# A change to a kernel

A Trainium2 kernel in raw Bass. Each change is traced through the code before it is run; then its result is given, and at the end why.

## The inputs

From the reference program:

~~~python
kernel_name = 'mk_early_fusion_d2_tok_img512_r4_0c64f0'
~~~

The reference program's inputs, by name, type and shape:

~~~text
x: float32 [64, 3, 176, 208]
txt: float32 [64, 128, 128]
L0_tok_W: float32 [128, 768]
L0_tok_b: float32 [128]
L0_tok_cls_token: float32 [1, 1, 128]
L0_tok_pos_emb: float32 [1, 144, 1]
L0_attn_Wq: float32 [128, 128]
L0_attn_bq: float32 [128]
L0_attn_Wk: float32 [128, 128]
L0_attn_bk: float32 [128]
L0_attn_Wv: float32 [128, 128]
L0_attn_bv: float32 [128]
L0_attn_Wo: float32 [128, 128]
L0_attn_bo: float32 [128]
L0_attn_gamma: float32 [128]
L0_attn_beta: float32 [128]
L0_ffn_Wr: float32 [8, 128]
L0_ffn_br: float32 [8]
L0_ffn_W1: float32 [8, 128, 256]
L0_ffn_b1: float32 [8, 256]
L0_ffn_W2: float32 [8, 256, 128]
L0_ffn_b2: float32 [8, 128]
L1_attn_Wq: float32 [128, 128]
L1_attn_Wk: float32 [128, 128]
L1_attn_Wv: float32 [128, 128]
L1_attn_Wg: float32 [128, 8]
L1_attn_Wo: float32 [128, 128]
L1_attn_bo: float32 [128]
L1_ffn_Wg: float32 [128, 16]
L1_ffn_bg: float32 [16]
L1_ffn_We: float32 [16, 128, 128]
L1_ffn_be: float32 [16, 128]
~~~

## The kernel

This version passes the check below. Parts that the changes do not touch are left out, as marked.

~~~python
import concourse.bass as bass
from concourse import mybir
from contextlib import ExitStack
B = 64
D = 128
PATCHES = 143
LX = PATCHES + 1
TXT = 128
L = LX + TXT
KC = 768 // 128
H = 8
DH = D // H
T = L // H
HALF = L // 2
E1 = 8
HID = 256
E2 = 16
PHI = 2 * DH
FK = H * PHI
FW = 3 * FK + D
RT = -(-L // 3)
TILES = ((0, 0), (1, RT), (2, L - RT))
KT = ((0, RT), (RT, RT), (2 * RT, L - 2 * RT))
SUB = 32
# ... lines 25 to 31 stand in the diff
    def __init__(self, eng, s, per_round):
        self.eng, self.s, self.per_round, self.n, self.r = eng, s, per_round, 0, 0
    def start(self, r):
        self.n, self.r = 0, r
    def link(self, ins):
        self.n += 1
        ins.then_inc(self.s, 1)
        self.eng.wait_ge(self.s, self.r * self.per_round + self.n)
    def end(self):
        assert self.n == self.per_round, (self.n, self.per_round)
def known(b, least):
    return not isinstance(b, int) or b >= least
def images(nc, x, txt, tok_w, pos, vecs, wqkv, wo, wr, br, w1, w2, b2, wp, ident, tri, expert_rows, h2_d, feat_d):
# ... lines 45 to 47 left out
    AX = mybir.AxisListType
    ctx = ExitStack()
    with ctx:
# ... lines 51 to 61 left out
        w2_s = sb("w2_s", [128, E1, 2, D])
        b2_s = sb("b2_s", [E1, D])
        wp_s = sb("wp_s", [128, 3 * D + H])
        ident_s = sb("ident_s", [128, 128])
# ... lines 66 to 72 left out
        def vec(name):
            i = VECS.index(name)
            return vec_s[:, i:i + 1]
# ... lines 76 to 84 left out
        qkd = sb("qkd", [DH + 1, 3, H, L])
        vaug = sb("vaug", [RT, H, 3, DH + 1])
        nmx = sb("nmx", [RT, 2, 3])
# ... lines 88 to 104 left out
        gl = sb("gl", [128, 2, 2, L])
        hs = sb("hs", [128, 2, 2, L])
        h2 = sb("h2", [128, L])
        x3 = sb("x3", [128, L])
        relu = sb("relu", [RT, 3, 2, H, PHI])
        prod = sb("prod", [RT, 3, 2 * H, PHI])
        fsum = sb("fsum", [RT, 3, 2 * H])
        val = sb("val", [RT, 3, H, DH])
        bta = sb("bta", [RT, 3, H])
        feat = sb("feat", [RT, 3, FW])
        P = ctx.enter_context(nc.psum_tensor("P1", [128, 8, 512], f32))
# ... lines 116 to 136 left out
        v_tr = sem("v_tr")
        vaug_ready = sem("vaug_ready")
        s_mm = sem("s_mm")
        max_ready = sem("max_ready")
        max_tr = sem("max_tr")
        max_row = sem("max_row")
# ... lines 143 to 160 left out
        up_mm = sem("up_mm")
        gelu_done = sem("gelu_done")
        bc_mm = sem("bc_mm")
        hs_ready = sem("hs_ready")
        down_mm = sem("down_mm")
        h2_ready = sem("h2_ready")
        h2_stored = sem("h2_stored")
        proj_mm = sem("proj_mm")
        proj_out = sem("proj_out")
        feat_ready = sem("feat_ready")
        feat_stored = sem("feat_stored")
        router_step = sem("router_step")
        feature_step = sem("feature_step")
        class Norm:
            def __init__(self, name, half):
# ... lines 176 to 183 left out
                self.bc_mm = sem(name + "_bc_mm")
                self.ready = sem(name + "_ready")
        ln1, lny, ln2, ln3 = Norm("ln1", 0), Norm("lny", 1), Norm("ln2", 1), Norm("ln3", 0)
        loads = [(tokw_s, tok_w), (vec_s, vecs), (wqkv_s, wqkv), (wo_s, wo), (wr_s, wr), (br_s, br), (w1_s, w1),
                 (w2_s, w2), (b2_s, b2), (wp_s, wp), (ident_s, ident), (tri_s, tri), (erow_s, expert_rows),
                 (pos_s, pos)]
# ... lines 190 to 204 stand in the diff
                return b if isinstance(b, int) else sp.snap(b)
            def load_x(b):
                sp.dma_start(xb[:, :, :], x[bass.ds(b, 1)].rearrange("o p c n -> p (o c) n")).then_inc(x_in, 16)
            def load_txt(b, p):
                sp.dma_start(h0[:, p, LX:L], txt[bass.ds(b, 1)].rearrange("o p n -> p (o n)")).then_inc(txt_in, 16)
            def relayout(a, s):
                for j in range(H):
                    sp.dma_start(qkd[1:DH + 1, a, :, j * T:(j + 1) * T],
# ... lines 213 to 220 stand in the diff
                    if start and known(i, 1):
                        if tail:
                            sp.wait_ge(h1_ready, i)
                        load_txt(ahead, 1 - p)
                    if heads:
                        if tail and not start:
                            sp.wait_ge(h1_ready, i)
                        sp.wait_ge(ctx_out, (i + 1) * H)
                        sp.dma_start(ctx_d.rearrange("j d n -> d j n"), ctxu[:, :, :]).then_inc(ctx_stored, 16)
# ... lines 230 to 235 stand in the diff
                        sp.wait_ge(v_out, i + 2)
                        sp.dma_start(qkv_d.rearrange("j d n -> (j d) n"),
                                     qkvT[:, :, :].rearrange("p a n -> p (a n)")).then_inc(qkv_stored, 16)
                        sp.wait_ge(qkv_stored, (i + 2) * 16)
# ... lines 240 to 251 stand in the diff
                          .then_inc(h2_stored, 16)
            for dst, src in loads:
                sp.dma_start(dst[:], src).then_inc(consts_in, 16)
# ... lines 255 to 268 left out
            sp.wait_ge(h2_stored, B * 16)
            sp.wait_ge(feat_stored, B * 48)
        @block.tensor
        def _(pe):
            mm = nc.tensor.matmul
            def mean(n, src):
                mm(P[:, 6, 0:L], mean_w[:, :], src, start=True, stop=True).then_inc(n.mean_mm, 1)
# ... lines 276 to 280 left out
            def spread(n, b):
                pe.wait_ge(n.diag_ready, b + 1)
                for t, s in TILES:
                    last = mm(P[:, 7, s:s + RT], ones_s[0:RT, :], diag[:, n.half, t, :], start=True, stop=True)
                last.then_inc(n.bc_mm, 1)
            def begin(k, b, p):
                if k == 0:
                    pe.wait_ge(x_in, (b + 1) * 16)
                    for c in range(KC):
                        last = mm(P[:, 6, 0:PATCHES], tokw_s[:, c, :], xb[:, c, :], start=(c == 0), stop=(c == KC - 1))
                    last.then_inc(tok_mm, 1)
                elif k == 1:
                    pe.wait_ge(h0_ready, b + 1)
                    pe.wait_ge(txt_in, (b + 1) * 16)
# ... lines 295 to 353 stand in the diff
                    last.then_inc(comb_tr, 1)
            def scores(b, h):
                for a in range(2):
                    for t, (k0, nk) in enumerate(KT):
                        last = mm(P[0:nk, a, t * HALF:(t + 1) * HALF], qkd[:, 0, h, k0:k0 + nk],
                                  qkd[:, 1, h, a * HALF:(a + 1) * HALF], start=True, stop=True)
                last.then_inc(s_mm, 1)
            def shifted(b, h):
                pe.wait_ge(max_row, b * H + h + 1)
                if h:
                    pe.wait_ge(probs, b * H + h)
                for a in range(2):
                    for t, (k0, nk) in enumerate(KT):
                        last = mm(P[0:nk, 2 + a, t * HALF:(t + 1) * HALF], qkd[:, 1, h, k0:k0 + nk],
                                  qkd[:, 0, h, a * HALF:(a + 1) * HALF], start=True, stop=True)
                last.then_inc(st_mm, 1)
            def values(b, h):
                pe.wait_ge(probs, b * H + h + 1)
                if h:
                    pe.wait_ge(ctx_out, b * H + h)
                for t, (k0, nk) in enumerate(KT):
                    last = mm(P[0:DH + 1, 4, 0:L], vaug[0:nk, h, t, :], pT[0:nk, h % 2, t, :],
                              start=(t == 0), stop=(t == 2))
                last.then_inc(pv_mm, 1)
            def up(b, e):
                if e >= 2:
                    pe.wait_ge(gelu_done, b * 2 * E1 + 2 * (e - 1))
                for k in range(2):
# ... lines 382 to 390 stand in the diff
                        pe.wait_ge(k_in, (i + 1) * 16 * H)
                        pe.wait_ge(v_in, (i + 1) * 16 * H)
                        if known(i, 2):
                            pe.wait_ge(h2_ready, i - 1)
                        scores(i, 0)
                        for h in range(H):
                            for t, (k0, nk) in enumerate(KT):
                                c = (h * 3 + t) * (DH + 1)
# ... lines 399 to 423 stand in the diff
                        values(i, H - 1)
                    if experts:
                        up(i - 1, 0)
                        pe.wait_ge(combT_ready, i)
                        if heads:
                            pe.wait_ge(ctx_out, (i + 1) * H)
                        mm(P[:, 5, 0:L], b2_s[:, :], combT[:, :], start=True, stop=False)
                    for e in range(E1):
# ... lines 432 to 455 stand in the diff
        @block.gpsimd
        def _(pool):
            pool.memset(zero_row[:, :], 0.0).then_inc(zeros_set, 1)
            pool.memset(qkd[0:1, 0, :, :], 0.0).then_inc(row_cleared, 1)
            pool.wait_ge(zeros_set, 1)
            zeros = zero_row[:, :].unsqueeze(1).to_broadcast([1, H, L])
            with pool.Fori(0, B - 1) as b:
                pool.wait_ge(st_mm, (b + 1) * H)
                nc.gpsimd.tensor_tensor(qkd[0:1, 0, :, :], zeros, zeros, ALU.add).then_inc(row_cleared, 1)
        @block.scalar
        def _(act):
            A = nc.scalar.activation
            def squares(n, b):
                act.wait_ge(n.centred, b + 1)
                A(sq[:, n.half, :], xc[:, n.half, :], ACT.Square).then_inc(n.squared, 1)
            def deviation(n, b):
                act.wait_ge(n.var_mm, b + 1)
                A(sd[:, n.half, :], P[0:RT, 7, 0:3], ACT.Sqrt, bias=eps_s[0:RT, :]).then_inc(n.sd_ready, 1)
            def begin(k, b):
                if k == 1:
# ... lines 476 to 487 stand in the diff
                act.wait_ge(proj_mm, b * 3 + t + 1)
                src = P[0:RT, 6 + t % 2, :]
                kq = src[:, 0:2 * D].rearrange("p (a h d) -> p a h d", a=2, h=H)
# ... lines 491 to 525 stand in the diff
                act.wait_ge(pv_mm, b * H + h + 1)
                if h == 0 and known(b, 1):
# ... lines 528 to 544 stand in the diff
                              P[0:RT, 2:4, 0:3 * HALF].rearrange("p a (t c) -> p a t c", t=3),
                              ACT.Exp, scale=DH ** -0.5).then_inc(probs, 1)
                        if tail:
# ... lines 548 to 561 stand in the diff
                            if project:
# ... lines 563 to 569 stand in the diff
        def _(dve):
            V = nc.vector
            mid = Chain(dve, router_step, ROUTER_STEPS)
            mem = Chain(dve, feature_step, FEATURE_STEPS)
            def centre(n, src, b):
                dve.wait_ge(n.mean_mm, b + 1)
                V.tensor_tensor(xc[:, n.half, :], src, P[:, 6, 0:L], ALU.subtract).then_inc(n.centred, 1)
            def invert(n, b):
                dve.wait_ge(n.sd_ready, b + 1)
                V.reciprocal(rstd[:, n.half, :], sd[:, n.half, :]).then_inc(n.rstd_ready, 1)
                dve.wait_ge(n.rstd_ready, b + 1)
                V.tensor_tensor(diag[:, n.half, :, :], ident_s[0:RT, 0:RT].unsqueeze(1).to_broadcast([RT, 3, RT]),
                                rstd[:, n.half, :].unsqueeze(2).to_broadcast([RT, 3, RT]), ALU.mult)\
                 .then_inc(n.diag_ready, 1)
            def scaled(n, dst, b):
                dve.wait_ge(n.bc_mm, b + 1)
                V.tensor_tensor(dst, xc[:, n.half, :], P[:, 7, 0:L], ALU.mult).then_inc(n.ready, 1)
            def begin(k, b, p):
                if k == 0:
                    dve.wait_ge(tok_mm, b + 1)
                    V.tensor_tensor(h0[:, p, 1:LX], P[:, 6, 0:PATCHES], pos_s[:, 1:LX], ALU.add).then_inc(h0_ready, 1)
                elif k == 1:
# ... lines 592 to 636 stand in the diff
            def middle(k, b, p):
                if k == 0:
                    mid.start(b)
                    dve.wait_ge(den_in, (b + 1) * 16)
                    mid.link(V.reciprocal(den[:, :], den[:, :]))
                    dve.wait_ge(cfm_in, (b + 1) * 16)
                    V.tensor_tensor(cfm[:, :], cfm[:, :], den[:, :], ALU.mult).then_inc(cfm_ready, 1)
                elif k == 1:
                    dve.wait_ge(wo_mm, b + 1)
                    V.scalar_tensor_tensor(y1[:, :], P[:, 6, 0:L], vec("bo"), xn1[:, p, :], ALU.add, ALU.add)\
                     .then_inc(y1_ready, 1)
# ... lines 648 to 675 stand in the diff
                    mid.link(V.tensor_tensor(ex[:, :, :], ex[:, :, :], r8[:, :].unsqueeze(2).to_broadcast([RT, 3, E1]),
                                             ALU.mult))
                    mine = ex[:, :, :].unsqueeze(3).to_broadcast([RT, 3, E1, E1])
                    other = ex[:, :, :].unsqueeze(2).to_broadcast([RT, 3, E1, E1])
                    mid.link(V.tensor_tensor(cmp1[:, :, :, :], other, mine, ALU.is_gt))
                    mid.link(V.tensor_tensor(cmp2[:, :, :, :], other, mine, ALU.is_equal))
                    mid.link(V.tensor_tensor(cmp2[:, :, :, :], cmp2[:, :, :, :],
                                             tri_s[0:RT, :, :].unsqueeze(1).to_broadcast([RT, 3, E1, E1]), ALU.mult))
                    mid.link(V.tensor_tensor(cmp1[:, :, :, :], cmp1[:, :, :, :], cmp2[:, :, :, :], ALU.add))
                    mid.link(V.tensor_reduce(rank[:, :, :], cmp1[:, :, :, :], AX.X, ALU.add))
# ... lines 686 to 723 stand in the diff
                            dve.wait_ge(h2_stored, (i - 1) * 16)
                        V.tensor_tensor(h2[:, :], h1[:, :], P[:, 5, 0:L], ALU.add).then_inc(h2_ready, 1)
            V.memset(mean_w[:, :], 1.0 / D).then_inc(consts_set, 1)
            V.memset(ones_s[:, :], 1.0).then_inc(consts_set, 1)
            V.memset(eps_s[:, :], 1e-5).then_inc(consts_set, 1)
            V.memset(qkd[0:1, 1:3, :, :], 1.0).then_inc(consts_set, 1)
            V.memset(P[:, :, :], 0.0).then_inc(consts_set, 1)
            dve.wait_ge(consts_in, 16 * len(loads))
            dve.wait_ge(consts_set, 5)
            V.tensor_scalar(pos_s[:, 1:LX], pos_s[:, 1:LX], vec("tok_b"), None, ALU.add).then_inc(pos_ready, 1)
            V.tensor_scalar(h0[:, :, 0:1], pos_s[:, 0:1].unsqueeze(1).to_broadcast([128, 2, 1]), vec("cls"), None,
# ... lines 735 to 741 stand in the diff
    f32 = mybir.dt.float32
    ALU = mybir.AluOpType
    ACT = mybir.ActivationFunctionType
    NSUB = -(-L // SUB)
    LAST = (L - SUB) // 2
    ctx = ExitStack()
    with ctx:
# ... lines 749 to 753 left out
        eye_s = sb("eye_s", [128, SUB, 4, SUB])
        mask_s = sb("mask_s", [128, B])
# ... lines 756 to 767 left out
        P = ctx.enter_context(nc.psum_tensor("P2", [128, 8, 512], f32))
# ... lines 769 to 800 left out
        def _(sp):
            def at(b):
                return b if isinstance(b, int) else sp.snap(b)
            def sub(n, p0):
                quads = [at(p0 + 4 * c) for c in range(QUADS)]
                for c in range(QUADS):
                    if c >= 2 or known(n, 1):
                        sp.wait_ge(kqt_ready, n * PAIRS + 4 * (c - 1))
                    for k in range(2):
                        sp.dma_start(kin[B * k:B * k + B, c % 2, :, :],
                                     feat_v[k][:, bass.ds(quads[c], 4), 0:3 * FK]).then_inc(k_loaded[c % 2], 16)
                if known(n, 1):
                    sp.wait_ge(r2_ready, n * QUADS)
                for k in range(2):
                    sp.dma_start(vin[B * k:B * k + B, :, :],
                                 feat_v[k][:, bass.ds(quads[0], PAIRS), 3 * FK:FW]).then_inc(v_loaded, 16)
# ... lines 817 to 829 left out
        def _(pe):
            mm = nc.tensor.matmul
# ... lines 832 to 950 left out
        def _(act):
            A = nc.scalar.activation
            def sub(n):
# ... lines 954 to 968 left out
                for i in range(0, 2 * NT, 2):
                    act.wait_ge(low_tr, n * 2 * NT + i + 1)
                    A(low[:, 4 * (i // 2):4 * (i // 2) + 4, 0:3:2, :],
                      P[:, 4 + i % 4, :].rearrange("p (t k s) -> p t k s", t=4, k=2)[:, :, :, 0:SUB],
                      ACT.Copy, scale=-1.0).then_inc(low_even, 1)
                for i in range(0, NT, 2):
                    act.wait_ge(inv_tr, n * NT + i + 1)
                    A(invT[:, :, 4 * i:4 * i + 4].rearrange("p q t -> p t q"),
                      P[:, 4 + i % 4, :].rearrange("p (t q) -> p t q", t=4), ACT.Copy).then_inc(invT_even, 1)
                def take_u1(c):
                    act.wait_ge(u1_mm, n * QUADS + c + 1)
                    A(u1[:, c % 2, :, :].rearrange("p a n -> p (a n)"), P[:, c % 2, :], ACT.Copy).then_inc(u1_ready, 1)
                def take_u2(c):
                    act.wait_ge(u2_mm, n * QUADS + c + 1)
                    A(u2[:, c % 2, :, :].rearrange("p a n -> p (a n)"), P[:, c % 2, :], ACT.Copy).then_inc(u2_ready, 1)
# ... lines 984 to 993 left out
        def _(dve):
            V = nc.vector
            chain = Chain(dve, solve_step, SOLVE_STEPS)
            def sub(n):
# ... lines 998 to 1006 left out
                for i in range(1, 2 * NT, 2):
                    dve.wait_ge(low_tr, n * 2 * NT + i + 1)
                    V.tensor_scalar(low[:, 4 * (i // 2):4 * (i // 2) + 4, 1:4:2, :],
                                    P[:, 4 + i % 4, :].rearrange("p (t k s) -> p t k s", t=4, k=2)[:, :, :, SUB:B],
                                    -1.0, None, ALU.mult).then_inc(low_odd, 1)
# ... lines 1012 to 1014 left out
                for s in range(SUB - 1):
# ... lines 1016 to 1019 left out
                    ins = V.tensor_tensor(inv[:, below, :, 0:s + 1], inv[:, below, :, 0:s + 1],
# ... lines 1021 to 1050 left out
def experts_out(nc, read_d, h2_d, vecs, wo1, wg, bg, we, be, ident, expert_numbers, out):
# ... lines 1052 to 1055 left out
    AX = mybir.AxisListType
    R = B // GRP
    ctx = ExitStack()
    with ctx:
# ... lines 1060 to 1096 left out
        P = ctx.enter_context(nc.psum_tensor("P3", [128, 8, 512], f32))
# ... lines 1098 to 1131 left out
        def _(sp):
            def at(b):
                return b if isinstance(b, int) else sp.snap(b)
# ... lines 1135 to 1139 left out
            def load_h2(first):
                sp.dma_start(h2[:, :, :], h2_d[bass.ds(first, GRP)].rearrange("o p n -> p o n")).then_inc(h2_in, 16)
# ... lines 1142 to 1145 left out
            for dst, src in loads:
                sp.dma_start(dst[:], src).then_inc(consts3_in, 16)
# ... lines 1148 to 1160 left out
        def _(pe):
            mm = nc.tensor.matmul
            def group(r):
# ... lines 1164 to 1170 left out
                for u in range(GRP):
                    pe.wait_ge(rf_ready, r * GRP + u + 1)
                    mm(P[:, 2 * u, 0:L], wo1_s[:, :], rf[:, u, :], start=True, stop=True).then_inc(wo1_mm, 1)
                for u in range(GRP):
                    pe.wait_ge(h3_ready, r * GRP + u + 1)
                    mm(P[:, 2 * u, 0:L], mean3[:, :], h3[:, u, :], start=True, stop=True).then_inc(mean_mm, 1)
# ... lines 1177 to 1191 left out
                mm(P[:, 3, 0:GRP], ones3[0:1, :], gate[:, :], start=True, stop=True).then_inc(gate_mm, 1)
                for u in range(GRP):
                    pe.wait_ge(wsel_ready, r * GRP + u + 1)
                    mm(P[:, 2 * u, 0:L], wsel[:, u, :], x4[:, u, :], start=True, stop=True).then_inc(y_mm, 1)
# ... lines 1196 to 1201 left out
        def _(act):
            A = nc.scalar.activation
            def group(r):
                for u in range(GRP):
                    act.wait_ge(read_tr, r * GRP + u + 1)
                    A(rf[:, u, :], P[:, 2 * u, 0:L], ACT.Copy).then_inc(rf_ready, 1)
                for u in range(GRP):
                    act.wait_ge(centred, r * GRP + u + 1)
                    A(sq[:, u, :], xc[:, u, :], ACT.Square).then_inc(squared, 1)
                for u in range(GRP):
                    act.wait_ge(var_mm, r * GRP + u + 1)
                    A(sd[:, u, :], P[0:RT, 2 * u + 1, 0:3], ACT.Sqrt, bias=eps3[0:RT, :]).then_inc(sd_ready, 1)
                act.wait_ge(sc_ready, r + 1)
                A(sc[:, :, :], sc[:, :, :], ACT.Exp).then_inc(sc_exp, 1)
                act.wait_ge(gate_mm, r + 1)
                A(gcol[:, :], P[:, 3, 0:GRP], ACT.Copy).then_inc(gcol_ready, 1)
                for u in range(GRP):
                    e = act.value_load(best[0:1, u:u + 1], min_val=0, max_val=E2 - 1)
                    act.wait_ge(gcol_ready, r + 1)
                    A(wsel[:, u, :], we_s[:, bass.ds(e * D, D)], ACT.Copy, scale=gcol[:, u:u + 1]).then_inc(wsel_ready, 1)
                    A(bsel[:, u:u + 1], be_s[:, bass.ds(e, 1)], ACT.Copy, scale=gcol[:, u:u + 1]).then_inc(bsel_ready, 1)
# ... lines 1223 to 1228 left out
        def _(dve):
            V = nc.vector
            chain = Chain(dve, gate_step, GATE_STEPS)
            def group(r):
# ... lines 1233 to 1242 left out
                for u in range(GRP):
                    dve.wait_ge(sd_ready, r * GRP + u + 1)
                    V.reciprocal(rstd[:, u, :], sd[:, u, :]).then_inc(rstd_ready, 1)
# ... lines 1246 to 1249 left out
                for u in range(GRP):
                    dve.wait_ge(spread_mm, r * GRP + u + 1)
                    V.tensor_tensor(x4[:, u, :], xc[:, u, :], P[:, 2 * u + 1, 0:L], ALU.mult).then_inc(x4_ready, 1)
                dve.wait_ge(x4_ready, (r + 1) * GRP)
                V.tensor_reduce(msum[:, :], x4[:, :, :], AX.X, ALU.add).then_inc(msum_ready, GRP)
# ... lines 1255 to 1281 left out
            V.memset(mean3[:, :], 1.0 / D).then_inc(consts3_set, 1)
# ... lines 1283 to 1288 left out
def early_fusion(nc, x, txt, tok_w, pos, vecs, wqkv, wo, wr, br, w1, w2, b2, wp, wo1, wg, bg, we, be,
# ... lines 1290 to 1292 left out
    feat_d = nc.dram_tensor("feat_d", [B, L, FW], f32).ap()
# ... lines 1294 to 1344 left out
~~~

## The check

Each version is built for the chip and then run in the instruction-level simulator with its race detector on. The run must end, and the outputs must be finite and agree with the reference within bounds. A version can fail by a data race, a semaphore race, a deadlock, NaN or inf, wrong values, a read of memory that it has not written, or a refusal by the build. The simulator fills memory that was never written with NaN and refuses most reads of bytes that still belong to an earlier tile.

## Change 1, to the kernel above

~~~diff
--- before.py
+++ after.py
@@ -25,7 +25,7 @@
 PAIRS = 16
 QUADS = PAIRS // 4
 GRP = 4
-ROUTER_STEPS, FEATURE_STEPS, SOLVE_STEPS, GATE_STEPS = 11, 10, 2 * (SUB - 1), 10
+ROUTER_STEPS, FEATURE_STEPS, SOLVE_STEPS, GATE_STEPS = 11, 11, 2 * (SUB - 1), 10
 VECS = ("tok_b", "cls", "bq", "bk", "bv", "bo", "gamma", "beta", "bo1") + tuple(f"b1_{i}" for i in range(2 * E1))
 NV = len(VECS)
 class Chain:
@@ -190,15 +190,18 @@
         NSET = 6
         block = ctx.enter_context(nc.Block())
         def schedule(round_):
-            round_(0, 0, tail=False, experts=False, project=False)
-            round_(1, 1, project=False)
-            round_(2, 0)
-            with round_.eng.Fori(3, B - 2, 2) as i:
+            round_(0, 0, with_features=False, tail=False, experts=False, project=False)
+            round_(1, 1, with_features=False, project=False)
+            round_(2, 0, with_features=False)
+            round_(3, 1)
+            round_(4, 0)
+            with round_.eng.Fori(5, B - 2, 2) as i:
                 round_(i, 1)
                 round_(i + 1, 0)
             round_(B - 1, 1, start=False)
             round_(B, 0, heads=False, start=False)
             round_(B + 1, 1, heads=False, start=False, tail=False, experts=False)
+            round_(B + 2, 0, heads=False, start=False, tail=False, experts=False, project=False)
         @block.sync
         def _(sp):
             def at(b):
@@ -213,8 +216,9 @@
                                  qkv_d[j, :, a * L:(a + 1) * L].rearrange("d (h t) -> d h t", h=H)).then_inc(s, 16)
             class Round:
                 eng = sp
-                def __call__(self, i, p, heads=True, tail=True, experts=True, start=True, project=True):
-                    ahead, behind, last = at(i + 1), at(i - 1), at(i - 2)
+                def __call__(self, i, p, with_features=True, heads=True, tail=True, experts=True, start=True,
+                             project=True):
+                    ahead, behind, last = at(i + 1), at(i - 1), at(i - 3)
                     if start:
                         sp.wait_ge(tok_mm, i + 1)
                         load_x(ahead)
@@ -230,6 +234,12 @@
                         sp.wait_ge(ctx_stored, (i + 1) * 16)
                         sp.dma_start(cfm[:, :], ctx_d[:, 1:DH + 1, :]).then_inc(cfm_in, 16)
                         sp.dma_start(den[:, :], ctx_d[:, 0:1, :].to_broadcast([H, DH, L])).then_inc(den_in, 16)
+                    if with_features:
+                        sp.wait_ge(feat_ready, i - 2)
+                        for t, s in TILES:
+                            r = 2 * RT - s if t == 2 else 0
+                            sp.dma_start(feat_d[bass.ds(last, 1), s + r:s + RT, :].rearrange("o p n -> (o p) n"),
+                                         feat[r:RT, t, :]).then_inc(feat_stored, 16)
                     if start:
                         sp.wait_ge(q_out, i + 2)
                         sp.wait_ge(k_out, i + 2)
@@ -240,12 +250,6 @@
                         relayout(0, q_in)
                         relayout(1, k_in)
                         relayout(2, v_in)
-                    if project:
-                        sp.wait_ge(feat_ready, i - 1)
-                        for t, s in TILES:
-                            r = 2 * RT - s if t == 2 else 0
-                            sp.dma_start(feat_d[bass.ds(last, 1), s + r:s + RT, :].rearrange("o p n -> (o p) n"),
-                                         feat[r:RT, t, :]).then_inc(feat_stored, 16)
                     if experts:
                         sp.wait_ge(h2_ready, i)
                         sp.dma_start(h2_d[bass.ds(behind, 1)].rearrange("o p n -> p (o n)"), h2[:, :])\
@@ -295,59 +299,61 @@
                     mean(ln1, h0[:, p, :])
                 elif k == 2:
                     variance(ln1, b)
-                elif k == 3:
+                elif k == 4:
                     spread(ln1, b)
-                elif k == 4:
+                elif k == 5:
                     pe.wait_ge(ln1.ready, b + 1)
                     mm(P[:, 6, 0:L], wqkv_s[:, 0, :], xn1[:, p, :], start=True, stop=True).then_inc(q_mm, 1)
                     mm(P[:, 7, 0:L], wqkv_s[:, 1, :], xn1[:, p, :], start=True, stop=True).then_inc(k_mm, 1)
-                elif k == 5:
+                elif k == 6:
                     pe.wait_ge(q_out, b + 1)
                     mm(P[:, 6, 0:L], wqkv_s[:, 2, :], xn1[:, p, :], start=True, stop=True).then_inc(v_mm, 1)
             def finish(k, b, after_begin):
-                if k == 6:
+                if k == 7:
                     pe.wait_ge(h2_ready, b + 1)
                     if after_begin:
                         pe.wait_ge(v_out, b + 4)
                     mean(ln3, h2[:, :])
-                elif k == 7:
+                elif k == 8:
                     if after_begin:
                         pe.wait_ge(k_out, b + 4)
                     variance(ln3, b)
-                elif k == 8:
+                elif k == 10:
                     spread(ln3, b)
-                elif k == 9:
+                elif k == 11:
                     pe.wait_ge(ln3.ready, b + 1)
                     for t in range(2):
                         mm(P[0:RT, 6 + t, 0:3 * D + H], x3[:, t * RT:(t + 1) * RT], wp_s[:, :],
                            start=True, stop=True).then_inc(proj_mm, 1)
-                elif k == 10:
+                elif k == 12:
                     pe.wait_ge(proj_out, b * 3 + 1)
                     mm(P[0:RT, 6, 0:3 * D + H], x3[:, L - RT:L], wp_s[:, :], start=True, stop=True).then_inc(proj_mm, 1)
             def middle(k, b):
                 if k == 1:
                     pe.wait_ge(cfm_ready, b + 1)
+                    if known(b, 2):
+                        pe.wait_ge(proj_out, (b - 1) * 3)
                     mm(P[:, 6, 0:L], wo_s[:, :], cfm[:, :], start=True, stop=True).then_inc(wo_mm, 1)
                 elif k == 2:
                     pe.wait_ge(y1_ready, b + 1)
                     mean(lny, y1[:, :])
                 elif k == 3:
                     variance(lny, b)
-                elif k == 4:
+                elif k == 5:
                     spread(lny, b)
-                elif k == 6:
+                elif k == 8:
                     pe.wait_ge(h1_ready, b + 1)
                     mean(ln2, h1[:, :])
-                elif k == 7:
+                elif k == 9:
                     variance(ln2, b)
-                elif k == 8:
+                elif k == 11:
                     spread(ln2, b)
-                elif k == 9:
+                elif k == 12:
                     pe.wait_ge(ln2.ready, b + 1)
                     for t, s in TILES:
                         last = mm(P[0:RT, 7, t * E1:(t + 1) * E1], x2[:, s:s + RT], wr_s[:, :], start=True, stop=True)
                     last.then_inc(router_mm, 1)
-                elif k == 12:
+                elif k == 15:
                     pe.wait_ge(comb_ready, b + 1)
                     for t, s in TILES:
                         last = nc.tensor.transpose(P[0:E1, 6, s:s + RT], comb[:, t, :], ident_s[0:RT, 0:RT])
@@ -382,9 +388,23 @@
                     last = mm(P[:, 2 * (e % 2) + k, 0:L], w1_s[:, e, k * D:(k + 1) * D], x2[:, :],
                               start=True, stop=True)
                 last.then_inc(up_mm, 1)
+            def down(b, e):
+                pe.wait_ge(hs_ready, b * E1 + e + 1)
+                for k in range(2):
+                    last = mm(P[:, 5, 0:L], w2_s[:, e, k, :], hs[:, e % 2, k, :],
+                              start=False, stop=(e == E1 - 1 and k == 1))
+                last.then_inc(down_mm, 1)
+            def maxima(b, h):
+                pe.wait_ge(max_ready, b * H + h + 1)
+                if h:
+                    pe.wait_ge(max_row, b * H + h)
+                for t, (k0, nk) in enumerate(KT):
+                    last = nc.tensor.transpose(P[0:1, 5, k0:k0 + nk], nmx[0:nk, h % 2, t:t + 1], ident_s[0:nk, 0:nk])
+                last.then_inc(max_tr, 1)
             class Round:
                 eng = pe
-                def __call__(self, i, p, heads=True, tail=True, experts=True, start=True, project=True):
+                def __call__(self, i, p, with_features=True, heads=True, tail=True, experts=True, start=True,
+                             project=True):
                     if heads:
                         pe.wait_ge(row_cleared, i + 1)
                         pe.wait_ge(q_in, (i + 1) * 16 * H)
@@ -399,25 +419,19 @@
                                 last = nc.tensor.transpose(P[0:nk, 5, c:c + DH + 1], qkd[:, 2, h, k0:k0 + nk],
                                                            ident_s[0:DH + 1, 0:DH + 1])
                         last.then_inc(v_tr, 1)
+                        pe.wait_ge(vaug_ready, i + 1)
+                        maxima(i, 0)
                     for h in range(H):
-                        if heads:
-                            pe.wait_ge(max_ready, i * H + h + 1)
-                            if h == 0:
-                                pe.wait_ge(vaug_ready, i + 1)
-                            else:
-                                pe.wait_ge(max_row, i * H + h)
-                            for t, (k0, nk) in enumerate(KT):
-                                last = nc.tensor.transpose(P[0:1, 5, k0:k0 + nk], nmx[0:nk, h % 2, t:t + 1],
-                                                           ident_s[0:nk, 0:nk])
-                            last.then_inc(max_tr, 1)
-                            if h:
-                                values(i, h - 1)
+                        if heads and h + 1 < H:
+                            scores(i, h + 1)
+                        if heads and h:
+                            values(i, h - 1)
                         if tail:
                             middle(2 * h, i - 1)
+                        if heads and h + 1 < H:
+                            maxima(i, h + 1)
                         if heads:
                             shifted(i, h)
-                            if h + 1 < H:
-                                scores(i, h + 1)
                         if tail:
                             middle(2 * h + 1, i - 1)
                     if heads:
@@ -432,24 +446,19 @@
                         if experts:
                             if e + 1 < E1:
                                 up(i - 1, e + 1)
+                            if e:
+                                down(i - 1, e - 1)
                             mm(P[:, 4, 0:L], erow_s[:, e, :], combT[:, :], start=True, stop=True).then_inc(bc_mm, 1)
-                        if start:
-                            begin(2 * e, i + 1, 1 - p)
-                        if project:
-                            finish(2 * e, i - 2, start)
-                        if experts:
-                            pe.wait_ge(hs_ready, (i - 1) * E1 + e + 1)
-                            for k in range(2):
-                                last = mm(P[:, 5, 0:L], w2_s[:, e, k, :], hs[:, e % 2, k, :],
-                                          start=False, stop=(e == E1 - 1 and k == 1))
-                            last.then_inc(down_mm, 1)
-                        if start:
-                            begin(2 * e + 1, i + 1, 1 - p)
-                        if project:
-                            finish(2 * e + 1, i - 2, start)
+                        for k in (2 * e, 2 * e + 1):
+                            if start:
+                                begin(k, i + 1, 1 - p)
+                            if project:
+                                finish(k, i - 2, start)
+                    if experts:
+                        down(i - 1, E1 - 1)
             pe.wait_ge(consts_in, 16 * len(loads))
             pe.wait_ge(consts_set, NSET)
-            for k in range(6):
+            for k in range(7):
                 begin(k, 0, 0)
             pe.wait_ge(v_out, 1)
             schedule(Round())
@@ -476,12 +485,12 @@
                     squares(ln1, b)
                 elif k == 2:
                     deviation(ln1, b)
-                elif k == 4:
+                elif k == 5:
                     act.wait_ge(q_mm, b + 1)
                     A(qkvT[:, 0, :], P[:, 6, 0:L], ACT.Identity, bias=vec("bq")).then_inc(q_out, 1)
                     act.wait_ge(k_mm, b + 1)
                     A(qkvT[:, 1, :], P[:, 7, 0:L], ACT.Identity, bias=vec("bk")).then_inc(k_out, 1)
-                elif k == 5:
+                elif k == 6:
                     act.wait_ge(v_mm, b + 1)
                     A(qkvT[:, 2, :], P[:, 6, 0:L], ACT.Identity, bias=vec("bv")).then_inc(v_out, 1)
             def take(b, t):
@@ -491,35 +500,35 @@
                 A(relu[:, t, :, :, 0:DH], kq, ACT.Relu)
                 A(relu[:, t, :, :, DH:PHI], kq, ACT.Relu, scale=-1.0)
                 A(val[:, t, :, :], src[:, 2 * D:3 * D].rearrange("p (h d) -> p h d", h=H), ACT.Copy)
-                A(bta[:, t, :], src[:, 3 * D:3 * D + H], ACT.Exp, scale=-1.0).then_inc(proj_out, 1)
+                A(bta[:, t, :], src[:, 3 * D:3 * D + H], ACT.Tanh, scale=0.5).then_inc(proj_out, 1)
             def finish(k, b):
-                if k == 6:
+                if k == 7:
                     squares(ln3, b)
-                elif k == 7:
+                elif k == 8:
                     deviation(ln3, b)
-                elif k == 9:
+                elif k == 11:
                     if known(b, 1):
                         act.wait_ge(feat_ready, b)
                     take(b, 0)
                     take(b, 1)
-                elif k == 10:
+                elif k == 12:
                     take(b, 2)
             def middle(k, b):
                 if k == 2:
                     squares(lny, b)
                 elif k == 3:
                     deviation(lny, b)
-                elif k == 4:
+                elif k == 5:
                     act.wait_ge(lny.ready, b + 1)
                     A(z2[:, :], z1[:, :], ACT.Identity, bias=vec("beta"), scale=vec("gamma")).then_inc(z2_ready, 1)
-                elif k == 6:
+                elif k == 8:
                     squares(ln2, b)
-                elif k == 7:
+                elif k == 9:
                     deviation(ln2, b)
-                elif k == 10:
+                elif k == 13:
                     act.wait_ge(lg_ready, b + 1)
                     A(ex[:, :, :], lg[:, :, :], ACT.Exp).then_inc(ex_ready, 1)
-                elif k == 12:
+                elif k == 15:
                     act.wait_ge(comb_tr, b + 1)
                     A(combT[:, :], P[0:E1, 6, 0:L], ACT.Copy).then_inc(combT_ready, 1)
             def context(b, h):
@@ -528,17 +537,29 @@
                     act.wait_ge(ctx_stored, b * 16)
                 A(ctxu[:, :, h * T:(h + 1) * T], P[0:DH + 1, 4, 0:L].rearrange("p (j t) -> p j t", j=H),
                   ACT.Copy).then_inc(ctx_out, 1)
+            def row(b, h):
+                act.wait_ge(max_tr, b * H + h + 1)
+                A(qkd[0:1, 0, h, :], P[0:1, 5, 0:L], ACT.Copy).then_inc(max_row, 1)
+            def gelu(b, e):
+                act.wait_ge(up_mm, b * E1 + e + 1)
+                if e >= 2:
+                    act.wait_ge(hs_ready, b * E1 + e - 1)
+                for k in range(2):
+                    A(gl[:, e % 2, k, :], P[:, 2 * (e % 2) + k, 0:L], ACT.Gelu,
+                      bias=vec(f"b1_{2 * e + k}")).then_inc(gelu_done, 1)
             class Round:
                 eng = act
-                def __call__(self, i, p, heads=True, tail=True, experts=True, start=True, project=True):
+                def __call__(self, i, p, with_features=True, heads=True, tail=True, experts=True, start=True,
+                             project=True):
+                    if heads:
+                        row(i, 0)
                     for h in range(H):
-                        if heads:
-                            act.wait_ge(max_tr, i * H + h + 1)
-                            A(qkd[0:1, 0, h, :], P[0:1, 5, 0:L], ACT.Copy).then_inc(max_row, 1)
-                            if h:
-                                context(i, h - 1)
+                        if heads and h:
+                            context(i, h - 1)
                         if tail:
                             middle(2 * h, i - 1)
+                        if heads and h + 1 < H:
+                            row(i, h + 1)
                         if heads:
                             act.wait_ge(st_mm, i * H + h + 1)
                             A(pT[:, h % 2, :, :].rearrange("p t (a c) -> p a t c", a=2),
@@ -548,14 +569,11 @@
                             middle(2 * h + 1, i - 1)
                     if heads:
                         context(i, H - 1)
+                    if experts:
+                        gelu(i - 1, 0)
                     for e in range(E1):
-                        if experts:
-                            act.wait_ge(up_mm, (i - 1) * E1 + e + 1)
-                            if e >= 2:
-                                act.wait_ge(hs_ready, (i - 1) * E1 + e - 1)
-                            for k in range(2):
-                                A(gl[:, e % 2, k, :], P[:, 2 * (e % 2) + k, 0:L], ACT.Gelu,
-                                  bias=vec(f"b1_{2 * e + k}")).then_inc(gelu_done, 1)
+                        if experts and e + 1 < E1:
+                            gelu(i - 1, e + 1)
                         for k in (2 * e, 2 * e + 1):
                             if start:
                                 begin(k, i + 1)
@@ -563,7 +581,7 @@
                                 finish(k, i - 2)
             act.wait_ge(consts_in, 16 * len(loads))
             act.wait_ge(consts_set, NSET)
-            for k in range(6):
+            for k in range(7):
                 begin(k, 0)
             schedule(Round())
         @block.vector
@@ -592,45 +610,50 @@
                     dve.wait_ge(h0_ready, b + 1)
                     dve.wait_ge(txt_in, (b + 1) * 16)
                     centre(ln1, h0[:, p, :], b)
-                elif k == 2:
+                elif k == 3:
                     invert(ln1, b)
-                elif k == 3:
+                elif k == 4:
                     scaled(ln1, xn1[:, p, :], b)
             def finish(k, b):
-                if k == 6:
+                if k == 7:
                     dve.wait_ge(h2_ready, b + 1)
                     centre(ln3, h2[:, :], b)
-                elif k == 7:
+                elif k == 9:
                     invert(ln3, b)
-                elif k == 8:
+                elif k == 10:
                     scaled(ln3, x3[:, :], b)
-                elif k == 11:
+            def features(k, b):
+                r = relu[:, :, :, :, :].rearrange("p t a h f -> p t (a h) f")
+                g = bta[:, :, :].unsqueeze(3)
+                if k == 1:
                     mem.start(b)
                     dve.wait_ge(proj_out, (b + 1) * 3)
-                    r = relu[:, :, :, :, :].rearrange("p t a h f -> p t (a h) f")
-                    mem.link(V.tensor_tensor(prod[:, :, :, 1:PHI], r[:, :, :, 1:PHI], r[:, :, :, 0:PHI - 1], ALU.mult))
                     mem.link(V.tensor_tensor(prod[:, :, :, 0:1], r[:, :, :, 0:1], r[:, :, :, PHI - 1:PHI], ALU.mult))
-                elif k == 12:
-                    mem.link(V.tensor_reduce(fsum[:, :, :], prod[:, :, :, :], AX.X, ALU.add))
+                elif k in (2, 4):
+                    q = slice((k // 2 - 1) * H, k // 2 * H)
+                    mem.link(V.tensor_tensor(prod[:, :, q, 1:PHI], r[:, :, q, 1:PHI], r[:, :, q, 0:PHI - 1], ALU.mult))
+                elif k in (6, 7):
+                    q = slice((k - 6) * H, (k - 5) * H)
+                    mem.link(V.tensor_reduce(fsum[:, :, q], prod[:, :, q, :], AX.X, ALU.add))
+                elif k == 8:
                     mem.link(V.tensor_scalar(fsum[:, :, :], fsum[:, :, :], 1e-6, None, ALU.add))
                     mem.link(V.reciprocal(fsum[:, :, :], fsum[:, :, :]))
-                    mem.link(V.tensor_scalar(bta[:, :, :], bta[:, :, :], 1.0, None, ALU.add))
-                    mem.link(V.reciprocal(bta[:, :, :], bta[:, :, :]))
+                    mem.link(V.tensor_scalar(bta[:, :, :], bta[:, :, :], 0.5, 0.5, ALU.mult, ALU.add))
                     if known(b, 1):
                         dve.wait_ge(feat_stored, b * 48)
-                elif k in (13, 14):
-                    a = k - 13
+                elif k in (9, 10):
+                    a = k - 9
                     c = 2 * FK * a
                     f = V.tensor_tensor(feat[:, :, c:c + FK].rearrange("p t (h f) -> p t h f", h=H),
                                         prod[:, :, a * H:(a + 1) * H, :],
                                         fsum[:, :, a * H:(a + 1) * H].unsqueeze(3).to_broadcast([RT, 3, H, PHI]),
                                         ALU.mult)
                     mem.link(f)
-                elif k == 15:
-                    g = bta[:, :, :].unsqueeze(3)
+                elif k == 12:
                     mem.link(V.tensor_tensor(feat[:, :, FK:2 * FK].rearrange("p t (h f) -> p t h f", h=H),
                                              feat[:, :, 0:FK].rearrange("p t (h f) -> p t h f", h=H),
                                              g.to_broadcast([RT, 3, H, PHI]), ALU.mult))
+                elif k == 13:
                     V.tensor_tensor(feat[:, :, 3 * FK:FW].rearrange("p t (h f) -> p t h f", h=H),
                                     val[:, :, :, :], g.to_broadcast([RT, 3, H, DH]), ALU.mult).then_inc(feat_ready, 1)
                     mem.end()
@@ -648,28 +671,28 @@
                 elif k == 2:
                     dve.wait_ge(y1_ready, b + 1)
                     centre(lny, y1[:, :], b)
-                elif k == 3:
+                elif k == 4:
                     invert(lny, b)
-                elif k == 4:
+                elif k == 5:
                     scaled(lny, z1[:, :], b)
-                elif k == 5:
+                elif k == 6:
                     dve.wait_ge(z2_ready, b + 1)
                     V.tensor_tensor(h1[:, :], h0[:, p, :], z2[:, :], ALU.add).then_inc(h1_ready, 1)
-                elif k == 6:
+                elif k == 8:
                     dve.wait_ge(h1_ready, b + 1)
                     centre(ln2, h1[:, :], b)
-                elif k == 7:
+                elif k == 10:
                     invert(ln2, b)
-                elif k == 8:
+                elif k == 11:
                     scaled(ln2, x2[:, :], b)
-                elif k == 9:
+                elif k == 12:
                     dve.wait_ge(router_mm, b + 1)
                     mid.link(V.tensor_tensor(lg[:, :, :], P[0:RT, 7, 0:3 * E1].rearrange("p (t e) -> p t e", t=3),
                                              br_s[0:RT, :].unsqueeze(1).to_broadcast([RT, 3, E1]), ALU.add))
                     mid.link(V.tensor_reduce(r8[:, :], lg[:, :, :], AX.X, ALU.max))
                     V.tensor_tensor(lg[:, :, :], lg[:, :, :], r8[:, :].unsqueeze(2).to_broadcast([RT, 3, E1]),
                                     ALU.subtract).then_inc(lg_ready, 1)
-                elif k == 11:
+                elif k == 14:
                     dve.wait_ge(ex_ready, b + 1)
                     mid.link(V.tensor_reduce(r8[:, :], ex[:, :, :], AX.X, ALU.add))
                     mid.link(V.reciprocal(r8[:, :], r8[:, :]))
@@ -686,38 +709,43 @@
                     V.scalar_tensor_tensor(comb[:, :, :], rank[:, :, :], 2.0, ex[:, :, :], ALU.is_lt, ALU.mult)\
                      .then_inc(comb_ready, 1)
                     mid.end()
+            def maximum(b, h):
+                dve.wait_ge(s_mm, b * H + h + 1)
+                if h >= 2:
+                    dve.wait_ge(max_tr, b * H + h - 1)
+                V.tensor_reduce(nmx[:, h % 2, :], P[0:RT, 0:2, 0:3 * HALF].rearrange("p a (t c) -> p t a c", t=3),
+                                AX.XY, ALU.max, negate=True).then_inc(max_ready, 1)
             class Round:
                 eng = dve
-                def __call__(self, i, p, heads=True, tail=True, experts=True, start=True, project=True):
+                def __call__(self, i, p, with_features=True, heads=True, tail=True, experts=True, start=True,
+                             project=True):
+                    if heads:
+                        maximum(i, 0)
+                        dve.wait_ge(v_tr, i + 1)
+                        V.tensor_copy(vaug[:, :, :, :], P[0:RT, 5, 0:H * 3 * (DH + 1)].rearrange(
+                            "p (h t d) -> p h t d", h=H, t=3)).then_inc(vaug_ready, 1)
                     for h in range(H):
-                        if heads:
-                            dve.wait_ge(s_mm, i * H + h + 1)
-                            if h >= 2:
-                                dve.wait_ge(max_tr, i * H + h - 1)
-                            V.tensor_reduce(nmx[:, h % 2, :],
-                                            P[0:RT, 0:2, 0:3 * HALF].rearrange("p a (t c) -> p t a c", t=3),
-                                            AX.XY, ALU.max, negate=True).then_inc(max_ready, 1)
-                            if h == 0:
-                                dve.wait_ge(v_tr, i + 1)
-                                V.tensor_copy(vaug[:, :, :, :], P[0:RT, 5, 0:H * 3 * (DH + 1)].rearrange(
-                                    "p (h t d) -> p h t d", h=H, t=3)).then_inc(vaug_ready, 1)
-                        if tail:
-                            middle(2 * h, i - 1, 1 - p)
-                            middle(2 * h + 1, i - 1, 1 - p)
+                        if heads and h + 1 < H:
+                            maximum(i, h + 1)
+                        for k in (2 * h, 2 * h + 1):
+                            if tail:
+                                middle(k, i - 1, 1 - p)
+                            if with_features:
+                                features(k, i - 3)
                     for e in range(E1):
+                        if experts:
+                            dve.wait_ge(gelu_done, (i - 1) * 2 * E1 + 2 * e + 2)
+                            dve.wait_ge(bc_mm, (i - 1) * E1 + e + 1)
+                            if e >= 2:
+                                dve.wait_ge(down_mm, (i - 1) * E1 + e - 1)
+                            V.tensor_tensor(hs[:, e % 2, :, :], gl[:, e % 2, :, :],
+                                            P[:, 4, 0:L].unsqueeze(1).to_broadcast([128, 2, L]), ALU.mult)\
+                             .then_inc(hs_ready, 1)
                         for k in (2 * e, 2 * e + 1):
                             if start:
                                 begin(k, i + 1, 1 - p)
                             if project:
                                 finish(k, i - 2)
-                            if experts and k % 2 == 0:
-                                dve.wait_ge(gelu_done, (i - 1) * 2 * E1 + 2 * e + 2)
-                                dve.wait_ge(bc_mm, (i - 1) * E1 + e + 1)
-                                if e >= 2:
-                                    dve.wait_ge(down_mm, (i - 1) * E1 + e - 1)
-                                V.tensor_tensor(hs[:, e % 2, :, :], gl[:, e % 2, :, :],
-                                                P[:, 4, 0:L].unsqueeze(1).to_broadcast([128, 2, L]), ALU.mult)\
-                                 .then_inc(hs_ready, 1)
                     if experts:
                         dve.wait_ge(down_mm, i * E1)
                         if known(i, 2):
@@ -735,7 +763,7 @@
                             ALU.add).then_inc(consts_set, 1)
             dve.wait_ge(pos_ready, 1)
             dve.wait_ge(consts_set, NSET)
-            for k in range(6):
+            for k in range(7):
                 begin(k, 0, 0)
             schedule(Round())
 def memory(nc, feat_d, ident, eye_blocks, read_mask, read_d):
~~~

### Trace

1. The hunks in order.
 - Constants: `FEATURE_STEPS` goes from 10 to 11.
 - Schedule: rounds 3 and 4 are peeled, the loop starts at 5, and round B+2 and the flag `with_features` are added.
 - Sync: `last` becomes `i - 3`; the feat store moves before the qkv store.
 - PE: steps of `begin`, `finish` and `middle` are renumbered over banks 6 and 7. `middle` k=1 gains a `proj_out` wait.
 - PE: `down` and `maxima` become functions; `scores` (banks 0, 1) and `maxima` (bank 5) run a head earlier, and `down` (bank 5) runs one expert later.
 - ACT: steps are renumbered, Exp becomes Tanh on `bta`, and `row` and `gelu` run one ahead.
 - DVE: `features` leaves `finish` for the head loop of the next round; `maximum` runs one ahead; `hs` comes first in each expert trip.

2. Chain count for `mem`. Links: k=1 gives 1, k=2 and 4 give 2, k=6 and 7 give 2, k=8 gives 3, k=9 and 10 give 2, k=12 gives 1. The sum is 11, equal to `FEATURE_STEPS`. `mid` keeps 1 + 2 + 8 = 11. Both asserts hold.

3. Schedule. With B=64 the loop gives i = 5, 7, ..., 61, with i+1 reaching 62, then 63, 64, 65, 66. Parities alternate from round 3 with p=1. Features run in rounds 3 to 66 for batches 0 to 63; the store waits `feat_ready >= i - 2`, so 1 in round 3 and 64 in round 66. All 64 batches are covered.

4. Feature values. `0.5*tanh(0.5x)+0.5` equals the old `1/(1+exp(-x))`. In `prod`, k=2 gives heads 0:8 and k=4 gives 8:16; k=6 and 7 reduce the same halves, and column 0 is written at k=1. Every element is written before its reduction, with chain waits between. ScalarE provides Tanh, and the operands are in SBUF. Values close.

5. Feature buffers across the delay. Does `take(b)` overwrite `relu`, `val` or `bta` while batch b-1 still uses them? It does `act.wait_ge(feat_ready, b)`; features for b-1 run in the head part of the same round b+2, and `feat_ready` sits on the last reader. `feat` itself waits `feat_stored, b * 48` at k=8, before k=9 writes it. Closed.

6. Heads. `scores(i, h+1)` overwrites banks 0 and 1 after `maxima(i, h)` waited `max_ready, b*H+h+1`, so head h has been read. `maximum(h+1)` rewrites the `nmx` slot used at h-1, after `max_tr >= b*H+h`. `maxima(h+1)` waits `max_row >= b*H+h+1`, so bank 5 has been read by `row(h)`. For head 0 the preceding wait is `vaug_ready`.
 Cycle test, h=0: DVE needs scores(1), first on PE; maxima(1) needs that maximum and row(0), already issued; ACT row(1) needs maxima(1); shifted(0) follows. Nothing points backward. At the last trip, `h + 1 < H` drops the lookahead on all three engines.

7. Middle steps. y1 at DVE 1, mean at 2, variance 3, invert 4, spread and z2 at 5, h1 at 6, mean 8, variance 9, invert 10, spread 11, router 12, exp 13, rank 14, transpose 15. Each consumer's step is no earlier than its producer's, and at equal steps the order PE, DVE, ACT forms no loop with the head work in step 6.

8. Experts. `up(e+1)` reuses banks after `gelu_done` of e-1. `bc_mm` for e rewrites bank 4 after `down(e-1)` waited `hs_ready` for e-1. `hs(e)` waits `down_mm >= (i-1)*E1+e-1`, so down(e-2) is complete. At e=0, bank 4 is guarded by `ctx_out`. `gelu(e+1)` needs hs(e-1), a trip earlier on DVE. No cycle and no overwrite here.

9. Banks 6 and 7 in an ordinary round. `begin` 0 follows `combT_ready`; q and k follow `ln1.ready`; v follows `q_out`; `finish` 7 waits `v_out, b + 4`, which is i+2; variance waits `k_out`; projections follow `ln3.ready`; the third follows `proj_out, b*3+1`. The third result is left in bank 6 at k=12. Who protects that read in the next round?

10. In round i, `middle(1, i-1)` waits `proj_out >= (i-2)*3`, which covers batch i-3, finished in round i-1. For i=3 it is 3, covering batch 0. This closes rounds 3 to 64, because they have `tail`.

11. Round 65 has `tail=False, experts=False, heads=False, start=False`, but still projects batch 63. There `middle` is not called, so the new wait is absent. The first PE work is `finish(7, 63, False)`: `pe.wait_ge(h2_ready, b + 1)`, value 64, then `mean(ln3, h2[:, :])`, which writes `P[:, 6, 0:L]`. `after_begin` is False, so the `v_out` wait is skipped too.
 In round 64, PE k=12 wrote `P[0:RT, 6, ...]` for batch 62 after `proj_out >= 187`, and ACT `take(62, 2)` reads that bank, its last operation raising `proj_out` to 189.

12. Does `h2_ready` = 64 imply that take is finished? It comes from DVE at the end of round 64, after `down_mm >= 512`. That depends on hs for expert 7, which depends on `gelu_done` for expert 7. In the new ACT loop, `gelu(i-1, e+1)` for expert 7 is issued at the start of trip e=6, before k=12 in the same trip. ACT is strict FIFO, so gelu 7 completing says nothing about the take behind it. In the old order the take stood at k=10, trip 5, ahead of gelus 6 and 7, so `h2_ready` did cover it.

13. Other paths from `proj_out` 189 to PE: features of round 64 belong to batch 61 and wait only 186; features of batch 62 wait 189 in round 65, after `h2_ready` 64 was raised. The sync engine waits `feat_ready` and `h2_ready`, not `proj_out`. PE's own waits in trip 7 of round 64 are `hs_ready` only. So none of them orders the read before the write. Bank 7 is different: variance follows squares of batch 63 on ACT, which is behind the take.

14. The read and the write share bank 6 and partitions 0 to RT-1. The Trainium skill's PSUM page says two engines on one bank and quadrant must be kept apart by semaphores; the hardware neither stalls nor arbitrates. In time the take may usually finish first, since expert 7's remaining work intervenes, but no wait guarantees it.

15. Weighing: counts, values, head lookahead and the expert pipeline close. The remaining fault is the unordered bank 6 pair in round B+1, the one projecting round without the wait added to `middle`. A detector that follows semaphore order should report it as a data race; only one judging by actual timing would let it through.

Verdict before the run: it fails with a data race (chance of passing: 14 in 100).

### Result

The version failed with a data race.

~~~text
PsumBankConflict: PSUM bank conflict (core 0): PE WRITE(P1) and the earlier Activation READ(P1) both use PSUM bank 6, partitions 0-31, and nothing orders them: the earlier instruction is Activation instruction #4210 and engine PE is only synchronized with Activation instructions through #4206.
Prior Instruction I-4463 : ACT Activation out=[dt.float32@bta_set+16:[[24, 91], [1, 8]]] in=[dt.float32@P1_set+3456:[[4096, 91], [1, 8]], 0, 0.5, 0] func=ActivationFunctionType.Tanh  update:S[proj_out]++1
Current Instruction I-3375 :  PE Matmult wait:S[h2_ready]>=64 out=[dt.float32@P1_set+3072:[[4096, 128], [1, 272]]] in=[dt.float32@h2_set:[[272, 128], [1, 272]], dt.float32@mean_w_set:[[128, 128], [1, 128]]] start_tensor_calc=True stop_tensor_calc=True tile_size=(128, 128) tile_position=(0, 0)  update:S[ln3_mean_mm]++1
~~~

## Trying a fix

Step 11 found this fault. The message's wait, `h2_ready` >= 64, belongs to the PE write `mean(ln3, h2[:, :])` of batch 63 in bank 6. The earlier Activation read (#4210, Tanh, raising `proj_out`) is `take(62, 2)`; PE is synchronized only through #4206.

~~~diff
--- before.py
+++ after.py
@@ -314,4 +314,6 @@
                     if after_begin:
                         pe.wait_ge(v_out, b + 4)
+                    else:
+                        pe.wait_ge(proj_out, b * 3)
                     mean(ln3, h2[:, :])
                 elif k == 8:
~~~

For batch 63 the new wait asks for `proj_out` >= 189, the count that `take(62, 2)` reaches, so the bank 6 read precedes the mean. Batches 61 and 62 ask for 183 and 186, which `middle` has already required. All those takes depend on earlier PE work, so no cycle appears. Variance in bank 7 follows through the squares. Round 66 has no projection. A later fault could still be hidden, but the feature counts close. Chance of passing: 93 in 100.

The patched version passed the check.

The run confirms that the added wait closes the bank 6 pair and that no second fault or deadlock was behind it in the simulator; the patched version was not run on a chip. The patch cures the fault and keeps the whole change. Only batch 63 gains order, and it needs it. The forecast's bank 7 sentence guesses at the left-out body of `variance`.

## Why change 1 failed

The deciding rule is the Trainium skill's on PSUM: engines that share a bank and quadrant need a semaphore between their accesses. Before the change, ACT's in-order queue put the take ahead of the last gelus, so `h2_ready` covered the read. A chip overlap would raise `PSUM_COLLISION` and can corrupt the read; whether the two overlap there was not tested.

The trace in hindsight. The forecast before the first run was right. Steps 11 and 12 decided it: the skipped wait, then gelu 7 issued ahead of the take. The message confirms the pair, and its distance of four activations matches the four of one `take`.

Step 4 is false in "ScalarE provides Tanh, and the operands are in SBUF": the Tanh reads PSUM bank 6, as the message's `in=[dt.float32@P1_set+3456` shows, and writes SBUF.

Step 15 is false in "the one projecting round without the wait added": round 2 also projects and calls `middle(1, 1)`, where `known(1, 2)` is False. No earlier projection exists there, so it is harmless.

Step 13's bank 7 argument rests on the body of `variance`, which is left out. The passing run of the patched version shows that the simulator found no unordered pair in bank 7 either.

To carry over. When a change moves one operation ahead of another on an in-order engine, recheck every wait that covered the second only through the first's completion. Do so also in the drain rounds, whose flags skip the function holding the replacement wait.
